# A change to a kernel

A Trainium2 kernel in raw Bass. Each change is traced through the code before it is run; then its result is given, and at the end why.

## The inputs

The reference program's inputs, by name, type and shape:

~~~text
L0_attn_x: float32 [1, 2048, 512]
L0_attn_ln1_g: float32 [512]
L0_attn_ln1_b: float32 [512]
L0_attn_ln2_g: float32 [512]
L0_attn_ln2_b: float32 [512]
L0_attn_tm_decay: float32 [512]
L0_attn_tm_first: float32 [512]
L0_attn_tm_mk: float32 [1, 1, 512]
L0_attn_tm_mv: float32 [1, 1, 512]
L0_attn_tm_mr: float32 [1, 1, 512]
L0_attn_Wk: float32 [512, 512]
L0_attn_Wv: float32 [512, 512]
L0_attn_Wr: float32 [512, 512]
L0_attn_Wo: float32 [512, 512]
L0_attn_cm_mk: float32 [1, 1, 512]
L0_attn_cm_mr: float32 [1, 1, 512]
L0_attn_Wkey: float32 [2048, 512]
L0_attn_Wval: float32 [512, 2048]
L0_attn_Wcr: float32 [512, 512]
L0_ffn_w_gate_up: float32 [4096, 512]
L0_ffn_w_down: float32 [512, 2048]
~~~

## The kernel

This version passes the check below. Parts that the changes do not touch are left out, as marked.

~~~python
from contextlib import ExitStack
import concourse.bass as bass
from concourse import mybir
ALU = mybir.AluOpType
ACT = mybir.ActivationFunctionType
F32 = mybir.dt.float32
F32R = mybir.dt.float32r
P = 128
H = 512
INNER = 2048
TOKENS = 2048
KT = H // P
BT = 512
BLOCKS = TOKENS // BT
SUBS = BT // P
# ... lines 16 to 27 left out
RING = 4
# ... lines 29 to 35 left out
PAIRS = BLOCKS // 2
KEY_UNITS = INNER // (2 * P)
GATE_UNITS = INNER // P
KEYS = PAIRS * KEY_UNITS
# ... lines 40 to 43 left out
SEVEN = 7
# ... lines 45 to 47 left out
B11, B21, B22, T4, T1, T2, T3 = range(SEVEN)
# ... lines 49 to 74 left out
def tiles_in(u, slot):
    first, last = (tiles_until(u - 1), tiles_until(u)) if u else (0, 0)
# ... lines 77 to 95 left out
VAL_PAIRS = 3
VAL_NEAR = KEY_UNITS
VAL_FAR = VAL_NEAR + VAL_PAIRS
VAL_PLAIN = VAL_FAR + VAL_PAIRS
VAL_CHUNKS = KEYS - VAL_FAR
VAL_STEPS = [(c, right) for c in range(VAL_PAIRS) for right in (B11, T1)]
# ... lines 102 to 108 left out
def val_kept(r):
    c, right = VAL_STEPS[r]
# ... lines 111 to 119 left out
VAL_GROUPS = [(r, r, m, None) for r in range(2 * VAL_PAIRS) for m in range(2)]
VAL_READ = len(VAL_GROUPS)
VAL_GROUPS += [(val_step(c, right), val_step(c, right), m, (b, f + m)) for c in range(VAL_PAIRS)
               for right, b, f in ((B21, 0, 0), (B22, 1, 0), (T2, 1, 0), (T4, 0, 2), (T3, 1, 2)) for m in range(2)]
VAL_SEVEN = len(VAL_GROUPS)
# ... lines 125 to 129 left out
def val_groups(u, gap):
    if VAL_NEAR < u <= VAL_FAR:
        first = 4 * (u - VAL_NEAR - 1)
        return {1: (first,), 3: (first + 1,), 4: (first + 2,), 6: (first + 3,)}.get(gap, ())
    if not VAL_FAR < u <= KEYS + 1:
        return ()
    gaps = VAL_GAPS["far" if u <= VAL_PLAIN else "plain" if u < KEYS else "turn" if u == KEYS else "last"]
    if u <= VAL_PLAIN:
        first = VAL_READ + 10 * (u - VAL_FAR - 1)
    else:
        first = VAL_SEVEN + (8 * (u - VAL_PLAIN - 1) if u <= KEYS else len(VAL_GROUPS) - VAL_SEVEN - sum(gaps))
    first += sum(gaps[:gap])
    return tuple(range(first, first + gaps[gap]))
def val_bank(g):
    r, m = VAL_GROUPS[g][0], VAL_GROUPS[g][2]
    c, right = VAL_STEPS[r]
    if g < VAL_READ:
        return 2 * (r % 2) + m
    if g < VAL_SEVEN:
        return 2 * ((c + (right in (B22, T4))) % 2) + m
    return 2 * ((VAL_PAIRS + (g - VAL_SEVEN) // 2) % 2) + m
# ... lines 151 to 155 left out
    return max((n for n in range(r) if slots[n] == slots[r]), default=None)
def val_last_in(slot, slots):
    return max(r for r in range(len(VAL_STEPS)) if slots[r] == slot)
# ... lines 159 to 169 stand in the diff
ROWS_UNIT = tuple(MOVE_UNIT[j] + 1 for j in range(BLOCKS))
SQUARE = 32
SQUARES = P // SQUARE
MOVED = 16 * SQUARES * SQUARES
GROUPS = 2 * (KEY_UNITS - 1)
GROUP_UNIT = FIRST[3] + 2
SIDE_MADE = (B11, T1, T3, T2, B21, B22, T4)
def side_made(kk, c):
    return SEVEN * kk + SIDE_MADE.index(c) + 1
PLAIN_MADE = (B11, T1, B21, B22)
PLAIN_ORDER = ((0, 0), (0, 2), (0, 3), (0, 1), (1, 0), (1, 1), (1, 2), (1, 3))
# ... lines 181 to 188 left out
def weights_of(u):
    return u % KEY_UNITS if is_key(u) else KEY_UNITS + (u - KEYS) % GATE_UNITS
# ... lines 191 to 199 left out
LOADED = 16
MIXES = {"r": 0, "k": 1, "v": 2, "cr": 3, "ck": 4}
def build(nc, x, x_feat, wts, wide, tall, down, sums_of, vectors, identity, out):
    x_blocks = x.rearrange("o (b s p) h -> (o b) p s h", p=P, s=SUBS)
    out_blocks = out.rearrange("o (b s p) h -> (o b) p s h", p=P, s=SUBS)
    with ExitStack() as ctx:
        def sb(name, shape, dt=F32):
            return ctx.enter_context(nc.sbuf_tensor(name, shape, dt))
        def sem(name):
            return ctx.enter_context(nc.semaphore(name))
# ... lines 210 to 218 left out
        stats2 = sb("stats2", [P, SUBS, 2])
# ... lines 220 to 222 left out
        rstd2 = sb("rstd2", [P, SUBS])
        offsets = sb("offsets", [P, 3, SUBS])
        offset1, offset2 = offsets[:, 0:2, :], offsets[:, 2, :]
# ... lines 226 to 229 left out
        AT_WEIGHTS = AT_OPERAND + BLOCKS * KT * 2 * TILE
        AT_FEAT = AT_WEIGHTS + 16 * 2 * TILE
        AT_RESID = AT_FEAT + BLOCKS * SUBS * TILE
        AT_MADE = AT_RESID + BLOCKS * SUBS * TILE
# ... lines 234 to 244 left out
        resid = at("resid", AT_RESID, [P, BLOCKS, SUBS, H])
        made = at("made", AT_MADE, [P, RING, BT])
        extra = at("extra", AT_STAGING, [P, 2, BT])
        e2 = at("e2", AT_E2, [P, BT])
        ROW = 2 * TILE
        LEFT = 2 * SEVEN * HALF * 4
# ... lines 251 to 256 left out
        tall_staged = [at("tall_staged0", AT_WEIGHTS + 8 * ROW + LEFT, [P, H]),
                       at("tall_staged1", AT_WEIGHTS + LEFT, [P, H])]
        right = at("right", AT_WEIGHTS + 4 * ROW, [P, 2, 2, 2, H], F32R)
        inner = at("inner", AT_FEAT, [P, 4, 2, 2, BT], F32R)
        fin = raw
# ... lines 262 to 323 left out
        def val_plain(r, n):
            right = VAL_STEPS[r][1]
# ... lines 326 to 344 left out
        const_done, offset_made = sem("const_done"), sem("offset_made")
        ln_moments, ln_stats, ln_var = sem("ln_moments"), sem("ln_stats"), sem("ln_var")
        ln_rstd, half_set = sem("ln_rstd"), sem("half_set")
# ... lines 348 to 369 left out
        silu_done, gated = sem("silu_done"), sem("gated")
# ... lines 371 to 373 left out
        x2_gated, x2_made, x2_moments = sem("x2_gated"), sem("x2_made"), sem("x2_moments")
        z3_ready, z3_turned, z3_moved = sem("z3_ready"), sem("z3_turned"), sem("z3_moved")
# ... lines 376 to 379 left out
        val_loaded = w_loaded[5:9]
        val_hi, val_lo, val_sum = sem("val_hi"), sem("val_lo"), sem("val_sum")
# ... lines 382 to 387 stand in the diff
        last_centred = sem("last_centred")
        side_sums, side_hi, side_lo = sem("side_sums"), sem("side_hi"), sem("side_lo")
# ... lines 390 to 395 left out
        used = {B11: p1, T3: p7, T2: p6, B21: p2, T1: p5, T4: p4, B22: p3}
        def silu_by(u, n):
            return (4 * u if is_key(u) else 4 * KEYS + 2 * (u - KEYS)) + n + 1
# ... lines 399 to 401 left out
        def _(sp):
# ... lines 403 to 405 left out
            def keep_x1(b):
                sp.wait_ge(x_onto[b], 16)
                sp.dma_start(kept_x1[b], resid[:, b]).then_inc(x1_kept[b], 16)
# ... lines 409 to 430 left out
            def load_tall(u):
                for t, g, i in right_tiles(u):
                    if t < 2:
                        sp.wait_ge(cr_psum, SUBS * BLOCKS)
                    elif KEYS <= u < KEYS + 2:
                        sp.wait_ge(val_lo, 2 * (val_step(VAL_PAIRS - 1, T3) + 1))
# ... lines 437 to 441 left out
                    sp.dma_start(tall_staged[i][:], tall[t]).then_inc(tall_loaded[i], 16)
# ... lines 443 to 470 left out
            def load_val_w(r):
# ... lines 472 to 476 left out
                sp.wait_ge(sum_kept, LOADED + 64 * min(VAL_STEPS[r][0] + 1, VAL_PAIRS))
                for n in range(2):
                    sp.wait_ge(right_kept[n], LOADED + 16 * right_kept_until(KEY_UNITS if r >= 2 * VAL_PAIRS else VAL_PAIRS, n))
                sp.dma_start(val_w[:, slot].bitcast(F32), kept_w[val_kept(r)]).then_inc(val_loaded[slot], 16)
            def keep_near(c):
                sp.wait_ge(silu_done, silu_by(VAL_NEAR + c, 3))
                sp.dma_start(kept_val[c, :, 0:2, :], made[:, 2:4, :]).then_inc(b12_kept, 16)
                sp.wait_ge(val_sum, 2 * (c + 1))
                sp.dma_start(kept_val[c, :, 2:4, :], extra[:]).then_inc(t1_kept, 16)
            def load_back(c):
                if c == 0:
                    sp.wait_ge(val_lo, 2 * 2 * VAL_PAIRS)
# ... lines 489 to 495 stand in the diff
                for n in range(2):
                    sp.dma_start(tall_staged[n][:], kept_val[c, :, n, :]).then_inc(b12_there, 16)
            def load_fin(j, s):
                if s >= 2:
                    sp.wait_ge(x2_made, SUBS * j + s - 1)
                else:
                    sp.wait_ge(combo_lo, 2 * SEVEN * (2 + j // 2))
                sp.dma_start(fin[j % 2][:, 2 * (s % 2), :], kept_gate[j][:, s, :]).then_inc(fin_loaded[j % 2][s % 2], 16)
                sp.dma_start(fin[j % 2][:, 2 * (s % 2) + 1, :], kept_x1[j][:, s, :]).then_inc(fin_loaded[j % 2][s % 2], 16)
            def move_norm3(j, sources):
# ... lines 506 to 508 left out
                squares, place_of = (turned, raw[j]) if j < PAIRS else (raw[j % 2], resid[:, j])
# ... lines 510 to 515 left out
            def keep_rows(n):
                if n < FIRST_BY_FEATURE:
                    sp.wait_ge(rows_moved, rows_until(n) + 3)
                else:
                    sp.wait_ge(ln_rstd, 2 * BLOCKS + n)
                    sp.wait_ge(ln_stats, SUBS * (2 * BLOCKS + n + 1) + n - FIRST_BY_FEATURE + 1)
                sp.dma_start(rows[n].rearrange("n (p s) -> p n s", s=SUBS), row_stats[:]).then_inc(rows_moved, 16)
            def load_rows(n):
                sp.wait_ge(rows_moved, rows_until(n + 1) - 16)
                if n >= FIRST_BY_FEATURE:
                    sp.wait_ge(z3_ready, SUBS * n)
# ... lines 527 to 529 left out
            def load_down(q):
                if q:
                    sp.wait_ge(down_lo, 2 * q)
                else:
                    sp.wait_ge(right_lo, 2 * (2 * KEY_UNITS - 1))
                sp.dma_start(side_quarters(0), down[q]).then_inc(down_loaded, 16)
            def load_plain():
                sp.wait_ge(p3, UNITS - 1)
                for i in range(2):
                    sp.dma_start(plain_staged[:, i, :], tall[2 * KEY_UNITS + GATE_UNITS - 2 + i]).then_inc(down_loaded, 16)
            for n in range(SUBS):
                sp.dma_start(resid[:, 0, n], x_blocks[0][:, n, :]).then_inc(x_first[n], 16)
            load(range(ITEM_R, ITEM_O))
            sp.dma_start(resid[:, 1], x_blocks[1]).then_inc(x_loaded[0], 16)
            load(range(ITEM_O, ITEM_CR))
            for b in range(2, BLOCKS):
                sp.dma_start(resid[:, b], x_blocks[b]).then_inc(x_loaded[b - 1], 16)
# ... lines 547 to 627 left out
        def _(pe):
# ... lines 629 to 773 left out
            def value_group(g):
# ... lines 775 to 793 left out
                for i in range(2):
                    hi, lo = (val_w[:, slot, i, part, m * P:(m + 1) * P] for part in range(2))
                    first, last = begins and i == 0, ends and i == 1
# ... lines 797 to 840 left out
            def plain_tiles():
# ... lines 842 to 851 left out
                first = [f for b, f in PLAIN_ORDER if b == 0]
# ... lines 853 to 969 left out
        def _(act):
# ... lines 971 to 978 left out
            def rest_of(kind, b, k):
# ... lines 980 to 987 left out
                act.activation(made_at(n + k)[:, 1:BT], A[k][:, 0:BT - 1], ACT.Identity,
                               bias=vec[:, beta, k:k + 1], scale=rest_g[:, m, k:k + 1]).then_inc(rest_part, 1)
            def rest_of_ck(b):
                act.wait_ge(t2_psum, KT * (b + 1))
                for k in range(KT):
# ... lines 993 to 996 left out
                    act.activation(held[:, b, k, 1:BT], A[k][:, 0:BT - 1], ACT.Identity, bias=vec[:, 3, k:k + 1],
                                   scale=rest_g[:, MIXES["ck"], k:k + 1]).then_inc(ck_rest, 1)
# ... lines 999 to 1014 left out
            def norm1(b):
                act.wait_ge(rows_moved, rows_until(b - PAIRS) + 3)
                for s in range(SUBS):
                    act.activation(resid[:, b, s, :], resid[:, b, s, :], ACT.Identity, bias=offset1[:, b % 2, s:s + 1],
                                   scale=rstd1[:, b, 1, s:s + 1]).then_inc(z1_ready, 1)
            def norm2(b):
# ... lines 1021 to 1023 left out
                for s in range(SUBS):
                    act.activation(held[:, b, s, :], resid[:, b, s, :], ACT.Identity, bias=offset2[:, s:s + 1],
                                   scale=rstd2[:, s:s + 1]).then_inc(z2_ready, 1)
# ... lines 1027 to 1071 left out
            def unit_left_hi(u, part):
                if part == 0:
                    act.wait_ge(quart_loaded, LOADED + 16 * (fresh_until(u) + 1))
# ... lines 1075 to 1078 left out
                    if u - 2 in FRESH:
                        act.wait_ge(left_kept[u % 2], LOADED + 16 * same_parity(FRESH, u - 2))
# ... lines 1081 to 1084 left out
            def unit_right_hi(u):
                for t, g, i in right_tiles(u):
                    act.wait_ge(tall_loaded[i], LOADED + 16 * (out_place(g) + 1))
                    if KEYS <= g < KEYS + 2:
                        act.wait_ge(val_done, val_done_with(val_last_in(2 * (g % 2) + i, WEIGHT_SLOT), 0))
                    elif g >= 2:
                        act.wait_ge(out_psum, 2 * SUBS * (out_place(g) - 1))
                        act.wait_ge(right_kept[g % 2], LOADED + 16 * right_kept_until(min(g - 1, KEY_UNITS), g % 2))
                    else:
                        act.wait_ge(cr_psum, SUBS * BLOCKS)
                    act.activation(right[:, g % 2, i, 0, :], tall_staged[i][:], ACT.Copy).then_inc(right_hi, 1)
            def combo_hi_of(stage, c):
# ... lines 1097 to 1100 left out
                if c in (T1, T2, T3, T4):
                    act.wait_ge(t_made, 8 * stage + 2 * ((T3, T1, T2, T4).index(c) + 1))
                elif stage == 0:
                    act.wait_ge(ck_made, 2 * KT)
                elif stage == 1:
                    act.wait_ge(raw_back, 32)
                elif stage == 2:
                    act.wait_ge(z3_moved, PAIRS * MOVED)
                else:
                    act.wait_ge(z3_ready, SUBS * BLOCKS)
                for k in range(2):
# ... lines 1112 to 1121 stand in the diff
                    act.wait_ge(val_done, val_done_with(val_before(r, INNER_SLOT), 1))
                else:
                    act.wait_ge(out_psum, KEY_OUT - SUBS * (VAL_RING - 1 - r))
                act.activation(val_at(r, i, 0), val_plain(r, n), ACT.Copy).then_inc(val_hi, 1)
            def value_begun(m, first):
                f, g, scale = (m, VAL_READ - 4 + m, 1.0) if first else (2 + m, VAL_READ - 2 + m, -1.0)
                act.wait_ge(val_done, g + 1)
                act.wait_ge(sum_kept, LOADED + 32 * SUMS)
                act.activation(resid[:, 2, f, :], A[val_bank(g)][:], ACT.Copy, scale=scale).then_inc(val_copied, 1)
            def value_key_tile(u, n, source):
# ... lines 1132 to 1135 left out
                elif u <= VAL_FAR:
                    c = u - VAL_NEAR
                    act.wait_ge(val_sum, 2 * c)
                    if b == 0:
                        act.wait_ge(val_lo, 2 * (val_step(c - 1, B11) + 1))
                    else:
# ... lines 1142 to 1148 stand in the diff
                if b == 0 or is_far(u):
# ... lines 1150 to 1155 stand in the diff
                    act.activation(resid[:, j, s, :], A[s][:], ACT.Copy).then_inc(kv_copied, 1)
            def sum_hi_of(n):
                act.wait_ge(sum_made, 4 * (n + 1))
                act.wait_ge(sum_kept, LOADED + 32 * n)
                act.activation(sum_hi[:], sum_plain[:], ACT.Copy).then_inc(sum_split, 1)
            def inner_hi_tile(n, h, i):
                if KEYS <= h // 2 < KEYS + 2:
                    act.wait_ge(val_done, val_done_with(val_last_in(h % 4, INNER_SLOT), 1))
                elif h >= 4:
                    act.wait_ge(out_psum, SUBS * (2 * out_place(h // 2) + h % 2 - 3))
                act.activation(inner[:, h % 4, i, 0, :], made_at(n), ACT.Copy).then_inc(inner_hi, 1)
            def key_tile(u, n, source):
# ... lines 1168 to 1173 left out
                act.activation(made_at(tile), source[:], ACT.Silu).then_inc(silu_done, 1)
# ... lines 1175 to 1178 left out
                act.wait_ge(silu_done, tile + 1)
                inner_hi_tile(tile, 2 * u + b, i)
            def gate_tile(u, b, source):
# ... lines 1182 to 1188 left out
                else:
                    kk = chunk_of(u) - LAST_CHUNK - 1
                    act.wait_ge(side_lo, side_made(kk, T4 if u % 2 else (T1, T3)[b]))
                act.activation(made_at(tile), source[:], ACT.Silu).then_inc(silu_done, 1)
            def side_hi_of(kk, c):
# ... lines 1194 to 1201 left out
                if c in (T1, T3, T2, T4):
                    act.wait_ge(side_sums, 4 * kk + (T1, T3, T2, T4).index(c) + 1)
# ... lines 1204 to 1206 left out
            def plain_hi_of(n):
# ... lines 1208 to 1210 left out
                act.activation(side_at(KEY_UNITS - 1, c, 0), plain_plain(c), ACT.Copy).then_inc(side_hi, 1)
            def down_hi_of(q):
# ... lines 1213 to 1217 left out
                act.wait_ge(down_loaded, LOADED + 16 * (q + 1))
# ... lines 1219 to 1221 left out
            def plain_right_hi():
                act.wait_ge(down_loaded, LOADED + 16 * (GROUPS + 2))
# ... lines 1224 to 1230 left out
            def last_unit(u):
                q, kk, odd = u - GROUP_UNIT, chunk_of(u - 1) - LAST_CHUNK, u % 2
                act.wait_ge(p1, u + 1)
                act.wait_ge(silu_done, silu_by(u - 1, 1))
# ... lines 1235 to 1262 left out
                if not odd:
                    side_hi_of(kk, T4)
                act.wait_ge(p3, u + 1)
                gate_tile(u, 1, Y)
            def unit(u):
                after = stage_of(u + 1) if u + 1 < UNITS and stage_start(u + 1) else None
                act.wait_ge(p1, u + 1)
                if u:
                    act.wait_ge(silu_done, silu_by(u - 1, 3 if is_key(u - 1) else 1))
# ... lines 1272 to 1277 left out
                if after is not None:
                    combo_hi_of(after, B11)
                if VAL_FAR < u <= VAL_PLAIN:
                    value_hi(val_step(u - VAL_FAR - 1, T2))
# ... lines 1282 to 1284 left out
                act.activation(seventh[:], V[:], ACT.Copy).then_inc(seventh_copied, 1)
                if VAL_NEAR < u <= VAL_FAR:
# ... lines 1287 to 1292 stand in the diff
                    combo_hi_of(stage_of(u), T4)
                    combo_hi_of(stage_of(u), B22)
                if after is not None:
                    combo_hi_of(after, T3)
                if u + 1 in FRESH:
                    unit_left_hi(u + 1, 0)
                if 0 < u < KEY_UNITS:
                    unit_right_hi(u)
                if VAL_FAR < u <= VAL_PLAIN:
                    value_hi(val_step(u - VAL_FAR - 1, T3))
                spread = u in FIRST[1:] or after is not None
                if u + 1 in FRESH and not spread:
# ... lines 1305 to 1310 stand in the diff
                elif is_key(u):
                    key_tile(u, 0, X)
                    if u == 0:
                        unit_right_hi(u)
                else:
                    if u == FIRST[3] + 1:
# ... lines 1317 to 1324 stand in the diff
                    down_hi_of(0)
                if after is not None:
# ... lines 1327 to 1329 left out
                if after is not None:
                    combo_hi_of(after, T1)
# ... lines 1332 to 1334 left out
                if SUM_UNIT <= u < SUM_UNIT + SUMS:
                    sum_hi_of(u - SUM_UNIT)
                tile_of = key_tile if u < KEY_UNITS else value_key_tile
# ... lines 1338 to 1344 left out
                    tile_of(u, 3, Y)
                else:
# ... lines 1347 to 1352 stand in the diff
            act.activation(table[:], minus_half[:, 0, 0:1], ACT.Sigmoid)
            act.wait_ge(vec_loaded, 16)
# ... lines 1355 to 1416 left out
        def _(dve):
# ... lines 1418 to 1488 left out
            def norm1_scaled(b, tiles):
                dve.wait_ge(rows_moved, rows_until(b - PAIRS + 1))
                for k in tiles:
                    dve.wait_ge(centred, KT * (b - PAIRS) + k + 1)
                    tile, bank_of = (t.rearrange("q (s p) -> q s p", s=SUBS) for t in (held[:, b - PAIRS, k, :], A[k][:]))
                    scale = extra[:, 1, :].rearrange("q (p s) -> q s p", s=SUBS)
# ... lines 1495 to 1540 left out
            def wkv_weight(b, tiles=range(KT)):
                for j in tiles:
# ... lines 1543 to 1546 left out
                    dve.tensor_tensor(gate, gate, e2[:], ALU.mult).then_inc(g_e2, 1)
                    dve.wait_ge(g_e2, n)
                    dve.wait_ge(e2_inv, n)
                    dve.tensor_tensor(gate, B[j][:], gate, ALU.mult).then_inc(g_done, 1)
            def gated_value(b):
                n = operand_at("y", b)
                for j in range(KT):
# ... lines 1554 to 1556 left out
                    dve.tensor_tensor(made_at(n + j), B[j][:], gate_tile_of(b, j), ALU.mult).then_inc(op_made, 1)
            def back_to_first(b):
                dve.reciprocal(back[:, b, :], rstd1[:, b, 1, :]).then_inc(back_part, 1)
                dve.wait_ge(back_part, b + 1)
                dve.tensor_tensor(back[:, b, :], rstd1[:, b, 0, :], back[:, b, :], ALU.mult).then_inc(back_ready, 1)
            def output(b, s):
# ... lines 1563 to 1565 left out
                dve.scalar_tensor_tensor(out=resid[:, b, s, :], in0=resid[:, b, s, :], scalar=back[:, b, s:s + 1],
                                         in1=B[s][:], op0=ALU.mult, op1=ALU.add).then_inc(x1_ready, 1)
            def norm2_moments(b, s):
                dve.wait_ge(x1_ready, SUBS * b + s + 1)
                dve.bn_stats(moments[:, s, :], resid[:, b, s, :]).then_inc(ln_moments, 1)
            def norm2_stats(b):
                dve.wait_ge(ln_rstd, nth_norm(2, b) - 1)
                norm_stats(nth_norm(2, b), None, stats2, moments_there=True)
            def norm2_offset(b):
                dve.wait_ge(ln_rstd, nth_norm(2, b))
                dve.scalar_tensor_tensor(out=offset2, in0=stats2[:, :, 0], scalar=-1.0, in1=rstd2[:],
                                         op0=ALU.mult, op1=ALU.mult).then_inc(offset_made, 1)
            def norm2(b):
                dve.wait_ge(ln_rstd, nth_norm(2, b))
# ... lines 1580 to 1583 left out
                for s in range(SUBS):
                    dve.tensor_scalar(held[:, b, s, :], resid[:, b, s, :], stats2[:, s, 0:1], rstd2[:, s:s + 1],
                                      ALU.subtract, ALU.mult).then_inc(z2_ready, 1)
            def sums(u):
                done = 4 * fresh_until(u)
                dve.wait_ge(quart_loaded, LOADED + 16 * (fresh_until(u) + 1))
# ... lines 1590 to 1595 left out
            def right_sums(stage):
                if stage == 0:
                    dve.wait_ge(item_lo[ITEM_CR // KT], KT)
                    dve.wait_ge(ck_made, 2 * KT)
                elif stage == 1:
# ... lines 1601 to 1607 stand in the diff
                raw0, raw1 = right_raw(stage, 0), right_raw(stage, 1)
                for k in range(2):
                    dve.tensor_tensor(extra[:, k, :], raw1[:, k + 2, :], raw1[:, k, :],
# ... lines 1611 to 1614 left out
            def first_chunk_right_lo():
                for i in range(2):
                    dve.wait_ge(right_hi, i + 1)
                    dve.tensor_tensor(right[:, 0, i, 1, :], tall_staged[i][:], right[:, 0, i, 0, :].bitcast(F32),
# ... lines 1619 to 1624 left out
            def make_t2(stage, tiles=range(2)):
                dve.wait_ge(combo_lo, 2 * (SEVEN * stage + made_place(stage, B11) + 1))
                dve.wait_ge(t_made, 8 * stage + 4)
                for k in tiles:
                    dve.tensor_tensor(combined(stage, T2, k), combined(stage, B22, k), combined(stage, T1, k),
                                      ALU.subtract).then_inc(t_made, 1)
            def make_t4(stage):
                dve.wait_ge(combo_lo, 2 * (SEVEN * stage + made_place(stage, B21) + 1))
                dve.wait_ge(t_made, 8 * stage + 6)
                for k in range(2):
                    dve.tensor_tensor(combined(stage, T4, k), combined(stage, B21, k), combined(stage, T2, k),
# ... lines 1636 to 1646 left out
            def make_x2(j, s):
                tile = resid[:, j, s, :]
                dve.wait_ge(fin_loaded[j % 2][s % 2], LOADED + 32 * (2 * (j // 2) + s // 2 + 1))
                if j < PAIRS:
                    dve.wait_ge(added, SUBS * (2 * KEY_UNITS - 2 + j) + s + 1)
                else:
                    dve.wait_ge(kv_copied, SUBS * (j - PAIRS + 1))
                dve.tensor_tensor(tile, tile, fin[j % 2][:, 2 * (s % 2), :], ALU.mult).then_inc(x2_gated, 1)
                dve.wait_ge(x2_gated, SUBS * j + s + 1)
                dve.tensor_tensor(tile, tile, fin[j % 2][:, 2 * (s % 2) + 1, :], ALU.add).then_inc(x2_made, 1)
            def x2_sums(j, s):
                dve.wait_ge(x2_made, SUBS * j + s + 1)
                dve.bn_stats(moments[:, s, :], resid[:, j, s, :]).then_inc(x2_moments, 1)
            def x2_stats(j):
                if j == BLOCKS - 1:
                    dve.wait_ge(rows_moved, rows_until(j) - 16)
                elif j:
                    dve.wait_ge(z3_ready, SUBS * j)
                for s in range(SUBS):
                    dve.wait_ge(x2_moments, SUBS * j + s + 1)
                    dve.bn_aggr(stats2[:, s, :], moments[:, s, :]).then_inc(ln_stats, 1)
                dve.wait_ge(ln_stats, SUBS * (2 * BLOCKS + j + 1) + max(j - PAIRS, 0))
# ... lines 1669 to 1679 stand in the diff
                    dve.transpose(raw[j % 2][:, :, s * P:(s + 1) * P],
                                  resid[:, j, s, :].rearrange("q (k t) -> q k t", k=KT)).then_inc(z3_turned, 1)
            def norm3_turned(j, s):
                if j:
                    dve.wait_ge(z3_moved, j * MOVED)
                else:
                    dve.wait_ge(left_lo, 2 * KEY_UNITS)
                    dve.wait_ge(left_hi, 2 * KEY_UNITS)
                dve.wait_ge(z3_ready, SUBS * j + s + 1)
                dve.transpose(turned[:, :, s * P:(s + 1) * P],
                              fin[j][:, s, :].rearrange("q (k t) -> q k t", k=KT)).then_inc(z3_turned, 1)
            def norm3_rows(j, k):
                dve.wait_ge(z3_moved, (j + 1) * MOVED)
                dve.wait_ge(rows_moved, rows_until(j + 1))
                tile, plain, mean, scale = rows_of(j, k)
                dve.tensor_tensor(tile, plain, mean, ALU.subtract).then_inc(last_centred, 1)
                dve.wait_ge(last_centred, k - KT // 2 + 1)
                dve.tensor_tensor(tile, tile, scale, ALU.mult).then_inc(z3_ready, 1)
            def last_norm(u, slot):
                for j in range(BLOCKS):
                    for piece in range(NORM_PIECES):
                        if piece_at(j, piece) == 2 * u + slot:
                            if piece < SUBS:
                                make_x2(j, piece)
                            if 0 < piece <= SUBS:
                                x2_sums(j, piece - 1)
                            if piece == SUBS:
                                x2_stats(j)
                                if j >= PAIRS:
                                    x2_turned(j)
                            if piece > SUBS and j != PAIRS:
# ... lines 1711 to 1718 stand in the diff
            def value_t1(c, n):
                if c:
                    dve.wait_ge(val_lo, 2 * (val_step(c - 1, T1) + 1))
                    dve.wait_ge(t1_kept, LOADED + 16 * c)
                else:
                    dve.wait_ge(combo_lo, 2 * (SEVEN + made_place(1, T3) + 1))
                dve.wait_ge(silu_done, silu_by(VAL_NEAR + c, 2 + n))
# ... lines 1726 to 1746 stand in the diff
                    g = VAL_READ - 2 + m
                    dve.wait_ge(val_done, g + 1)
                    dve.wait_ge(val_copied, PAIRS + m + 1)
                    for f in (m, 2 + m):
                        dve.tensor_tensor(resid[:, 3, f, :], A[val_bank(g)][:], resid[:, 2, m, :],
                                          ALU.add).then_inc(val_begun, 1)
            def value_add(u, gap):
                for g in val_groups(u, gap):
# ... lines 1755 to 1763 left out
                    tile = resid[:, 2 + b, f, :]
                    dve.tensor_tensor(tile, A[val_bank(g)][:], tile, ALU.add).then_inc(val_added, 1)
            def value_whole():
                dve.wait_ge(val_added, VAL_SEVEN - VAL_READ)
                dve.wait_ge(val_copied, 2 * PAIRS)
                for m in range(2):
                    tile = resid[:, 2, 2 + m, :]
                    dve.tensor_tensor(tile, tile, resid[:, 3, 2 + m, :], ALU.add).then_inc(kv_whole, 1)
            def weight_sums(n):
                a21, a11, a12, a22 = (sum_parts[:, n % 2, q, :] for q in range(4))
                s1, s2, s3, s4 = (sum_plain[:, q, :] for q in range(4))
                dve.wait_ge(sum_loaded[n % 2], LOADED + 16 * (n // 2 + 1))
                dve.wait_ge(sum_kept, LOADED + 32 * n)
# ... lines 1777 to 1782 left out
            def seed(u):
# ... lines 1784 to 1787 left out
                elif is_key(u - 1):
                    dve.wait_ge(silu_done, silu_by(u - 1, 1))
# ... lines 1790 to 1793 left out
            def gate(u, b):
                n = 2 * (u - KEYS) + b
                dve.wait_ge(silu_done, silu_by(u, b))
# ... lines 1797 to 1801 left out
                dve.tensor_tensor(tile, (Z, V)[b][:], tile, ALU.mult).then_inc(gated, 1)
            def side_sum(kk, c):
                dve.wait_ge(gated, 2 * (FIRST[3] + 2 * kk - KEYS) + (2 if c == T1 else 4))
                if c == T1:
                    if kk:
                        dve.wait_ge(side_lo, side_made(kk - 1, T2))
                    else:
                        dve.wait_ge(combo_lo, 2 * SEVEN * STAGE_COUNT)
                    dve.tensor_tensor(extra[:, 0, :], made[:, 1, :], made[:, 0, :], ALU.subtract).then_inc(side_sums, 1)
                elif c == T3:
                    dve.wait_ge(side_sums, 4 * kk + 1)
                    dve.tensor_tensor(made[:, 1, :], made[:, 3, :], made[:, 1, :], ALU.subtract).then_inc(side_sums, 1)
                elif c == T2:
                    if kk:
                        dve.wait_ge(side_lo, side_made(kk - 1, T4))
# ... lines 1817 to 1857 left out
            def last_unit(u):
# ... lines 1859 to 1881 left out
                if not odd:
                    side_sum(kk, T4)
# ... lines 1884 to 1890 left out
            def unit(u):
                after = stage_of(u + 1) if u + 1 < UNITS and stage_start(u + 1) else None
                far = u - VAL_FAR - 1 if VAL_FAR < u <= VAL_PLAIN else None
# ... lines 1894 to 1899 left out
                    value_begin()
                if u == VAL_PLAIN + 1:
# ... lines 1902 to 1907 stand in the diff
                    combo_lo_of(after, B11)
                if u > VAL_FAR:
                    value_add(u, 0)
                some(0)
                if after is not None:
                    make_t2(after, range(1))
                if far is not None:
                    value_sums(far, T4)
# ... lines 1916 to 1918 left out
                if u > VAL_FAR:
                    value_add(u, 2)
# ... lines 1921 to 1928 stand in the diff
                    dve.wait_ge(combo_lo, 2 * (SEVEN * 2 + made_place(2, T4) + 1))
                    combo_lo_of(2, B22)
                if stage_start(u) and u and u != FIRST[2]:
                    combo_lo_of(stage_of(u), T4)
# ... lines 1933 to 1950 left out
                if u in SUMS_UNIT and is_key(u):
                    right_sums(SUMS_UNIT.index(u))
                if SUM_UNIT <= u < SUM_UNIT + SUMS:
                    weight_sums(u - SUM_UNIT)
                if after is not None:
                    combo_lo_of(after, T2)
# ... lines 1957 to 1963 left out
                if after is not None:
                    make_t4(after)
                if u > VAL_FAR:
                    value_add(u, 6)
                some(3)
# ... lines 1969 to 1974 stand in the diff
                    value_t1(u - VAL_NEAR, 0)
            first_norm1()
# ... lines 1977 to 2069 left out
        def _(pool):
# ... lines 2071 to 2076 left out
            def x_added(b):
                pool.wait_ge(z2_ready, SUBS * (b + 1))
                pool.dma_start(resid[:, b], x_blocks[b], accum_op=ALU.add).then_inc(x_onto[b], 16)
# ... lines 2080 to 2090 left out
            def norm1(b):
                pool.wait_ge(ln_var, 2 * b if b < BLOCKS - 1 else 2 * b + 1)
                pool.tensor_tensor(rstd1[:, b], var_eps[:], minus_half[:], ALU.pow).then_inc(ln_rstd, 1)
            def norm(n):
                pool.wait_ge(ln_var, n + (2 if n == nth_norm(2, 0) else BLOCKS - 1))
                scale = row_stats[:, 1, :] if n >= 2 * BLOCKS + PAIRS else rstd2[:]
                pool.tensor_tensor(scale, var_eps[:, 0], minus_half[:, 0], ALU.pow).then_inc(ln_rstd, 1)
# ... lines 2098 to 2117 left out
            def norm3_rows(j, k):
                pool.wait_ge(z3_moved, (j + 1) * MOVED)
                pool.wait_ge(x2_made, SUBS * (j + 1))
                pool.wait_ge(rows_moved, rows_until(j + 1))
                tile, plain, mean, scale = rows_of(j, k)
                pool.tensor_tensor(tile, plain, mean, ALU.subtract).then_inc(centred, 1)
                pool.wait_ge(centred, KT * j + k + 1)
                pool.tensor_tensor(tile, tile, scale, ALU.mult).then_inc(z3_ready, 1)
            def load_left(u):
                if u - 2 in FRESH:
                    pool.wait_ge(left_kept[u % 2], LOADED + 16 * same_parity(FRESH, u))
# ... lines 2129 to 2132 left out
            def unit_right_lo(u):
                for t, g, i in right_tiles(u):
                    pool.wait_ge(right_hi, t + 1)
                    pool.tensor_tensor(right[:, g % 2, i, 1, :], tall_staged[i][:],
                                       right[:, g % 2, i, 0, :].bitcast(F32), ALU.subtract).then_inc(right_lo, 1)
# ... lines 2138 to 2141 left out
            def value_lo(r, tiles=range(2)):
                for n in tiles:
                    i = val_order(r)[n]
# ... lines 2145 to 2150 stand in the diff
                    pool.tensor_tensor(sum_lo[:, q, :], sum_plain[:, q, :], sum_hi[:, q, :].bitcast(F32),
                                       ALU.subtract).then_inc(sum_low, 1)
            def gated_lo(u):
# ... lines 2154 to 2159 left out
            def plain_lo_of(n):
                pool.wait_ge(side_hi, SEVEN * (KEY_UNITS - 1) + n + 1)
                c = PLAIN_MADE[n]
                pool.tensor_tensor(side_at(KEY_UNITS - 1, c, 1), plain_plain(c),
                                   side_at(KEY_UNITS - 1, c, 0).bitcast(F32), ALU.subtract).then_inc(side_lo, 1)
# ... lines 2165 to 2175 left out
            def last_unit(u):
# ... lines 2177 to 2182 left out
                else:
                    for c in (B11, T1) if odd else (T3, T2, B21, B22):
# ... lines 2185 to 2189 left out
                if not odd:
                    side_lo_of(kk, T4)
            def unit(u):
# ... lines 2193 to 2196 left out
                    load_left(u + 1)
                if u == KEYS:
                    value_lo(val_step(VAL_CHUNKS - 1, B22), range(1, 2))
# ... lines 2200 to 2205 stand in the diff
                    gated_lo(u - 1)
                if u == FIRST[3] + 1:
                    side_lo_of(0, B11)
                    side_lo_of(0, T1)
                    down_lo_of(0)
                if u == FIRST[2]:
                    combo_lo_of(2, T4, T1)
# ... lines 2213 to 2216 left out
                if 0 < u < KEY_UNITS:
# ... lines 2218 to 2223 left out
                    if 2 * u == piece_at(j, SUBS):
                        norm(2 * BLOCKS + j)
                if 0 <= u - ROWS_UNIT[PAIRS] < KT:
# ... lines 2227 to 2237 stand in the diff
                    value_lo(val_step(u - VAL_FAR, B21))
                    if u + 1 == FIRST[2]:
                        combo_lo_of(2, T1, B21)
# ... lines 2241 to 2331 left out
~~~

## The check

Each version is built for the chip and then run in the instruction-level simulator with its race detector on. The run must end, and the outputs must be finite and agree with the reference within bounds. A version can fail by a data race, a semaphore race, a deadlock, NaN or inf, wrong values, a read of memory that it has not written, or a refusal by the build. The simulator fills memory that was never written with NaN and refuses most reads of bytes that still belong to an earlier tile. The race detector takes semaphore waits and drains, with what follows from them, as order. Queue order serves between TensorE's matmuls and transposes, except in the row-tile case below; on another engine it does not order a compute instruction's write after an earlier compute instruction's read, whatever the distance. It also counts as data races, when nothing orders them, two engines on one PSUM bank and 32-partition quadrant, reads included; two matmuls from different row tiles of one tiling mode into one bank and quadrant; and two Pool instructions in which different Q7 cores both read or both write the same 16 partitions, the cores being counted from each operand's start partition. A wait on an engine's compute instruction covers its earlier compute instructions. Most reads of SBUF or PSUM bytes last written under another tensor's name are refused, padding included.

## Change 1, to the kernel above

~~~diff
--- before.py
+++ after.py
@@ -159,11 +159,11 @@
 SUM_UNIT = 2
 SUMS = 2 * VAL_PAIRS
 NORM_PIECES = 7
-FIRST_PIECE = (2 * (KEY_UNITS + 1), 2 * (KEY_UNITS + 2) + 1, 2 * (KEYS + 2) + 1, 2 * (KEYS + 6) + 1)
+FIRST_PIECE = (2 * (KEY_UNITS + 1), 2 * (KEY_UNITS + 2) + 1, 2 * (KEYS + 1) + 1, 2 * (KEYS + 6) + 1)
 def piece_at(j, piece):
     if j >= PAIRS:
         return FIRST_PIECE[j] + 2 * piece + (2 if piece > SUBS else 0)
-    return FIRST_PIECE[j] + (min(piece, SUBS + 1) if j else piece)
+    return FIRST_PIECE[j] + (min(piece, SUBS + 1) if j else piece + (piece == SUBS + 1))
 def piece_unit(j, piece):
     return piece_at(j, piece) // 2
 MOVE_UNIT = tuple(piece_unit(j, NORM_PIECES - 1 if j < PAIRS else SUBS) + 1 for j in range(BLOCKS))
@@ -382,6 +382,7 @@
         b12_kept, t1_kept, val_there = w_loaded[9], w_loaded[16], w_loaded[17]
         val_done, val_copied, val_begun, val_added = (sem("val_done"), sem("val_copied"), sem("val_begun"),
                                                       sem("val_added"))
+        val_three = sem("val_three")
         kv_whole, kv_turned, kv_copied = sem("kv_whole"), sem("kv_turned"), sem("kv_copied")
         b12_there = w_loaded[18]
         centred, rows_moved = sem("centred"), sem("rows_moved")
@@ -489,7 +490,7 @@
                     sp.wait_ge(right_lo, 2 * KEY_UNITS - 2)
                 else:
                     sp.wait_ge(val_lo, 2 * (val_step(c - 1, T3) + 1))
-                    sp.wait_ge(val_sum, 2 * VAL_PAIRS + 6 * c)
+                    sp.wait_ge(val_sum, 2 * VAL_PAIRS + 4 * c)
                 sp.wait_ge(b12_kept, LOADED + 16 * VAL_PAIRS)
                 sp.wait_ge(t1_kept, LOADED + 16 * VAL_PAIRS)
                 sp.dma_start(extra[:], kept_val[c, :, 2:4, :]).then_inc(val_there, 16)
@@ -1112,10 +1113,12 @@
                     act.activation(combo[:, c, k, 0, :], combined(stage, c, k), ACT.Copy).then_inc(combo_hi, 1)
             def value_hi(r):
                 for n, i in enumerate(val_order(r)):
-                    if VAL_STEPS[r][1] in (T1, T2, T3, T4):
-                        c, right = VAL_STEPS[r]
+                    c, right = VAL_STEPS[r]
+                    if right == T3:
+                        act.wait_ge(val_three, 2 * c + n + 1)
+                    elif right in (T1, T2, T4):
                         act.wait_ge(val_sum, 2 * c + n + 1 if right == T1 else
-                                    2 * VAL_PAIRS + 6 * c + 2 * (T2, T4, T3).index(right) + n + 1)
+                                    2 * VAL_PAIRS + 4 * c + 2 * (T2, T4).index(right) + n + 1)
                     value_hi_tile(r, n, i)
             def value_hi_tile(r, n, i):
                 if r >= VAL_RING:
@@ -1142,7 +1145,8 @@
                         act.wait_ge(b12_kept, LOADED + 16 * c)
                 else:
                     c = u - VAL_FAR
-                    act.wait_ge(val_sum, 2 * VAL_PAIRS + 6 * min(c, VAL_PAIRS))
+                    act.wait_ge(val_sum, 2 * VAL_PAIRS + 4 * min(c, VAL_PAIRS))
+                    act.wait_ge(val_three, 2 * min(c, VAL_PAIRS))
                     last = (T4 if c <= VAL_PAIRS else B21) if b == 0 else B22
                     act.wait_ge(val_lo, 2 * (val_step(c - 1, last) + 1))
                 act.activation(made_at(tile), source[:], ACT.Silu).then_inc(silu_done, 1)
@@ -1150,6 +1154,11 @@
                     right = (B11, None) if is_near(u) else (B21, B22)
                     act.wait_ge(silu_done, silu_by(u, n))
                     value_hi_tile(val_step(u - (VAL_NEAR if is_near(u) else VAL_FAR), right[b]), n % 2, i)
+            def norm3(j):
+                act.wait_ge(offset_made, PAIRS + j + 1)
+                for s in range(SUBS):
+                    act.activation(fin[j][:, s, :], resid[:, j, s, :], ACT.Identity, bias=offset2[:, s:s + 1],
+                                   scale=rstd2[:, s:s + 1]).then_inc(z3_ready, 1)
             def value_turned(j):
                 act.wait_ge(kv_turned, SUBS * (j - PAIRS + 1))
                 for s in range(SUBS):
@@ -1287,6 +1296,8 @@
                     value_hi(val_step(u - VAL_NEAR - 1, T1))
                 if VAL_FAR < u <= VAL_PLAIN:
                     value_hi(val_step(u - VAL_FAR - 1, T4))
+                if u == VAL_FAR + 2:
+                    norm3(1)
                 if KEYS < u <= FIRST[3]:
                     gated_hi(u - 1)
                 if stage_start(u) and u:
@@ -1305,6 +1316,8 @@
                     unit_left_hi(u + 1, 1)
                 if after is not None:
                     combo_hi_of(after, T2)
+                if u == KEYS + 1:
+                    value_turned(PAIRS)
                 act.wait_ge(p2, u + 1)
                 if is_near(u) or is_far(u):
                     value_key_tile(u, 0, X)
@@ -1317,8 +1330,6 @@
                         side_hi_of(0, B11)
                         side_hi_of(0, T1)
                     gate_tile(u, 0, X)
-                if u == KEYS + 1:
-                    value_turned(PAIRS)
                 if KEYS <= u < FIRST[3]:
                     unit_right_hi(u)
                 if u == FIRST[3] + 1:
@@ -1347,6 +1358,8 @@
                     gate_tile(u, 1, Y)
                 if u == KEYS + 1:
                     value_turned(PAIRS + 1)
+                if u == VAL_FAR:
+                    norm3(0)
             act.dma_start(ident[:], identity).then_inc(ident_loaded, 16)
             act.dma_start(vec[:], vectors).then_inc(vec_loaded, 16)
             act.wait_ge(half_set, 1)
@@ -1601,7 +1614,7 @@
                     dve.wait_ge(raw_back, 32)
                 elif stage == 2:
                     dve.wait_ge(z3_moved, PAIRS * MOVED)
-                    dve.wait_ge(val_sum, 2 * VAL_PAIRS + 6 * VAL_PAIRS)
+                    dve.wait_ge(val_sum, 2 * VAL_PAIRS + 4 * VAL_PAIRS)
                     dve.wait_ge(val_lo, 2 * (val_step(VAL_PAIRS - 1, T2) + 1))
                 else:
                     dve.wait_ge(z3_ready, SUBS * BLOCKS)
@@ -1669,11 +1682,11 @@
                 if j >= PAIRS:
                     dve.tensor_copy(row_stats[:, 0, :], stats2[:, :, 0]).then_inc(ln_stats, 1)
                 dve.tensor_scalar(var_eps[:, 0], stats2[:, :, 1], EPS, None, ALU.add).then_inc(ln_var, 1)
-            def norm3(j, s):
-                dve.wait_ge(ln_rstd, 2 * BLOCKS + j)
-                dve.wait_ge(x2_made, SUBS * (j + 1))
-                dve.tensor_scalar(fin[j % 2][:, s, :], resid[:, j, s, :], stats2[:, s, 0:1], rstd2[:, s:s + 1],
-                                  ALU.subtract, ALU.mult).then_inc(z3_ready, 1)
+            def norm3_offset(j):
+                dve.wait_ge(ln_rstd, 2 * BLOCKS + j + 1)
+                dve.wait_ge(z3_ready, SUBS * j)
+                dve.scalar_tensor_tensor(out=offset2, in0=stats2[:, :, 0], scalar=-1.0, in1=rstd2[:],
+                                         op0=ALU.mult, op1=ALU.mult).then_inc(offset_made, 1)
             def x2_turned(j):
                 dve.wait_ge(x2_made, SUBS * (j + 1))
                 for s in range(SUBS):
@@ -1711,8 +1724,6 @@
                                 tiles = range(2 * (piece - SUBS - 1), 2 * (piece - SUBS))
                                 if j < PAIRS:
                                     for n in tiles:
-                                        norm3(j, n)
-                                    for n in tiles:
                                         norm3_turned(j, n)
                                 else:
                                     norm3_rows(j, KT // 2 + piece - SUBS - 1)
@@ -1726,21 +1737,17 @@
                 dve.tensor_tensor(extra[:, n, :], made[:, 2 + n, :], made[:, 1 - n, :],
                                   ALU.subtract).then_inc(val_sum, 1)
             def value_sums(c, right):
-                first = 2 * VAL_PAIRS + 6 * c
+                first = 2 * VAL_PAIRS + 4 * c
                 for n in range(2):
                     if right == T2:
                         dve.wait_ge(val_there, LOADED + 16 * (c + 1))
                         dve.wait_ge(silu_done, silu_by(VAL_FAR + c, 2 + n))
                         dve.tensor_tensor(extra[:, n, :], made[:, 2 + n, :], extra[:, n, :],
                                           ALU.subtract).then_inc(val_sum, 1)
-                    elif right == T4:
+                    else:
                         dve.wait_ge(val_sum, first + n + 1)
                         dve.wait_ge(val_lo, 2 * (val_step(c, B21) + 1))
                         dve.tensor_tensor(made[:, 1 - n, :], made[:, 1 - n, :], extra[:, n, :],
-                                          ALU.subtract).then_inc(val_sum, 1)
-                    else:
-                        dve.wait_ge(b12_there, LOADED + 32 * (c + 1))
-                        dve.tensor_tensor(tall_staged[n][:], made[:, 2 + n, :], tall_staged[n][:],
                                           ALU.subtract).then_inc(val_sum, 1)
             def value_begin():
                 for m in range(2):
@@ -1902,6 +1909,8 @@
                     value_whole()
                 if far is not None:
                     value_sums(far, T2)
+                if u == VAL_FAR + 2:
+                    norm3_offset(1)
                 if u == FIRST[3] + 1:
                     side_sum(0, T1)
                 if after is not None:
@@ -1921,8 +1930,6 @@
                 if after is not None:
                     make_t2(after, range(1, 2))
                     combo_lo_of(after, T3)
-                if far is not None:
-                    value_sums(far, T3)
                 if u + 1 in FRESH and u > 1 and u != FIRST[2] + 1:
                     sums(u + 1)
                 if u == FIRST[2]:
@@ -1969,6 +1976,8 @@
                 if after is not None and after != 2:
                     combo_lo_of(after, T1)
                 last_norm(u, 1)
+                if u == VAL_FAR:
+                    norm3_offset(0)
                 if u in SUMS_UNIT and not is_key(u):
                     right_sums(SUMS_UNIT.index(u))
                 if is_near(u):
@@ -2145,6 +2154,12 @@
                     pool.wait_ge(val_hi, 2 * r + n + 1)
                     pool.tensor_tensor(val_at(r, i, 1), val_plain(r, n), val_at(r, i, 0).bitcast(F32),
                                        ALU.subtract).then_inc(val_lo, 1)
+            def value_three(c):
+                for n in range(2):
+                    pool.wait_ge(b12_there, LOADED + 32 * (c + 1))
+                    pool.wait_ge(silu_done, silu_by(VAL_FAR + c, 2 + n))
+                    pool.tensor_tensor(tall_staged[n][:], made[:, 2 + n, :], tall_staged[n][:],
+                                       ALU.subtract).then_inc(val_three, 1)
             def sum_lo_of(n):
                 pool.wait_ge(sum_split, n + 1)
                 for q in (slice(0, 2), slice(2, 4)):
@@ -2200,6 +2215,7 @@
                 if VAL_NEAR < u <= VAL_FAR:
                     value_lo(val_step(u - VAL_NEAR - 1, T1))
                 if VAL_FAR < u <= VAL_PLAIN:
+                    value_three(u - VAL_FAR - 1)
                     for which in (T2, T4, T3):
                         value_lo(val_step(u - VAL_FAR - 1, which))
                 if KEYS < u <= FIRST[3]:
@@ -2227,11 +2243,11 @@
                     norm3_rows(PAIRS, u - ROWS_UNIT[PAIRS])
                 if 0 <= u - ROWS_UNIT[BLOCKS - 1] < KT // 2:
                     norm3_rows(BLOCKS - 1, u - ROWS_UNIT[BLOCKS - 1])
-                if SUM_UNIT <= u < SUM_UNIT + SUMS:
-                    sum_lo_of(u - SUM_UNIT)
                 if u < KEY_UNITS:
                     for n in range(4):
                         inner_lo_tile(4 * u + n, 2 * u + KEY_TILES[n][0], KEY_TILES[n][1])
+                if SUM_UNIT <= u < SUM_UNIT + SUMS:
+                    sum_lo_of(u - SUM_UNIT)
                 if is_near(u):
                     value_lo(val_step(u - VAL_NEAR, B11))
                 if is_far(u):
~~~

### Trace

1. The diff in order.
 - `FIRST_PIECE[2]` goes from 2*(KEYS+2)+1 to 2*(KEYS+1)+1. For j=0, piece 5 moves one slot later.
 - A new semaphore `val_three` is made.
 - The T3 sum moves from DVE (`val_sum`) to Pool (`value_three`, `val_three`). It still writes `tall_staged`. Every `6 * c` becomes `4 * c`, in `load_back`, `value_hi`, `value_key_tile`, `right_sums` and `value_sums`.
 - ScalarE gains `norm3(j)`, which writes `fin[j]`, reads `resid`, `offset2` and `rstd2`, and increments `z3_ready`. It is called after unit 11 and inside unit 13. DVE's `norm3(j, s)` becomes `norm3_offset(j)`, which writes `offset2` and increments `offset_made`.
 - `value_turned(PAIRS)` moves ahead of the `p2` wait.
 - Pool's `sum_lo_of` moves behind `inner_lo_tile`.

2. Constants: P=128, SUBS=4, BLOCKS=4, PAIRS=2, KEY_UNITS=8, KEYS=16, VAL_NEAR=8, VAL_FAR=11, VAL_PLAIN=14, MOVED=256. Pieces of j=0: 18, 19, 20, 21, 22, then 18+5+1=24 and 18+6=24. Pieces of j=1: 21 to 25, then 26 and 26. Pieces of j=2 start at 35, which is unit 17 slot 1. So `x2_stats(0)` runs at 22 (unit 11, slot 0), `x2_stats(1)` at 25 (unit 12, slot 1), the turning of j=0 at 24 (unit 12, slot 0) and that of j=1 at 26 (unit 13, slot 0).

3. T3 counts. `val_sum` now has 6 from `value_t1`, then 4 per chunk: T2 gives 6+4c+1 and +2, T4 gives +3 and +4. `value_hi` asks `2 * VAL_PAIRS + 4 * c + 2 * (T2, T4).index(right) + n + 1`. At c=0, T2 asks 7 and 8 and T4 asks 9 and 10. At c=2, T4 asks 17 and 18, and the last value is 18, the total `right_sums(2)` wants. The counts match.

4. Could Pool's T3 sum collide with its neighbours? Its inputs are covered by `b12_there, LOADED + 32 * (c + 1)` and `silu_done, silu_by(VAL_FAR + c, 2 + n)`. Its output is read by ScalarE after `val_three, 2 * c + n + 1`. The next load into `tall_staged` waits `val_lo, 2 * (val_step(c - 1, T3) + 1)`, a later Pool instruction, which covers the sum. `made[:, 2:4]` is rewritten only after `val_three, 2 * min(c, VAL_PAIRS)`. DVE's T4 sum writes only `made[:, 0:2]`. Both operands and the output are in SBUF, legal for Pool. This closes.

5. Can Pool's `value_three` stall its own T2 work? It needs the reload of `tall_staged`, sent directly after the reload of `extra` that T2 also needs, and the `silu_done` values of the previous unit. Neither comes from a later Pool instruction in the printed lines.

6. The new norm on DVE: at the end of unit 11, `if u == VAL_FAR: norm3_offset(0)`, whose first line is `dve.wait_ge(ln_rstd, 2 * BLOCKS + j + 1)`, so 9 for j=0. The deleted `norm3` waited `ln_rstd, 2 * BLOCKS + j`, so 8, for the same `rstd2`. Which number does Pool's `norm(8)` give on completion?

7. The count of `ln_rstd` follows from the numbering.
 - `norm2_stats` waits `nth_norm(2, b) - 1` before it refills the statistics, and `norm2` waits `nth_norm(2, b)` before it reads `rstd2`. Ordinals are therefore one-based, and a norm's own increment brings `ln_rstd` to its ordinal.
 - Pool's `norm(n)` waits `ln_var` at n+3. Pool's `norm1(b)` waits 2, 4, 7 for b=1, 2, 3, which is two increments per block plus one of an interleaved second norm. That interleaved norm waits n+2 = 5, so n=3, after norm1 of blocks 1 and 2.
 - Before the third norm, then: 3 first norms and 4 second norms, 7 in all, with 6+4=10 increments of `ln_var`. The third norm of j=0 is ordinal 8, and its `ln_var` wait is 11, exactly 10+1.
 - Block 0's first norm is not in this numbering.

8. Might `ln_rstd` hold an extra increment, say from block 0 in the left-out Pool lines, so that `norm(8)` brings it to 9? Then the old DVE wait for 8 would be met before `rstd2` was written, `norm2` would be one short in the same way, and `keep_rows`, which waits `ln_rstd, 2 * BLOCKS + n` before it sends the row scale, would send before the pow. All those readers use the ordinal itself, and the version before the change passes the race detector. So after `norm(8)` the value is 8.

9. What brings it to 9? `norm(9)`, for j=1, on Pool. It waits `ln_var` at 9+3=12. The twelfth increment is the `var_eps` line at the end of `x2_stats(1)`, on DVE in unit 12, slot 1. DVE issues in program order and stands at the end of unit 11 in `norm3_offset(0)`. The Trainium skill (PSUM page) states that VectorE's queue is strict FIFO, so unit 12's work cannot overtake the wait.

10. A second link closes the same circle. `x2_stats(1)` also waits `z3_ready, SUBS * j`, which is 4. Those four come from ScalarE's `norm3(0)`, which waits `offset_made, PAIRS + j + 1`, the increment of the very offset that DVE has not issued. Even apart from queue order, DVE's offset 0 needs the rstd of j=1, which needs statistics of j=1, which need `norm3(0)`, which needs offset 0.

11. For j=1 the wait is for 10, in unit 13. That is `norm(10)`, of j=2, whose `x2_stats(2)` sits at 35+8=43, unit 21. It would block in the same way.

12. Other engines: ScalarE stops in `norm3(0)` at the end of unit 11. TensorE and Pool then run out of inputs. No other printed instruction increments `ln_rstd` from 8 to 9.

13. Remaining places, briefly. `norm3_turned(0, s)` waits `z3_ready, s + 1`, which would cover ScalarE's writes of `fin[0]`. `norm3` reads `resid` and `rstd2` behind `offset_made`, which follows `ln_rstd` and so `ln_var` and `x2_made`. The count of earlier `offset_made` increments is in left-out lines. Pool's overwrite of `rstd2` for j=1 lies behind `z3_ready` at 4 through `x2_stats(1)`. `value_turned(PAIRS)` before the `p2` wait depends on `kv_turned`; its TensorE place is left out. The moved `sum_lo_of` waits only `sum_split` in its printed lines.

14. Weighing: T3's move closes by its counts. The wait for `ln_rstd` at 9 cannot be met, on every schedule, because its producer lies behind it on the same DVE queue. The residual doubt is an increment of `ln_rstd` in left-out lines, against which steps 7 and 8 speak. The forecast is a deadlock at the end of unit 11.

Verdict before the run: it deadlocks (chance of passing: 10 in 100).

### Result

The version deadlocked.

~~~text
DeadlockException: Deadlock detected!
simulate(): machine quiescent with 20 timeline(s) still parked — deadlock:
  core 0 I-10531: parked on SemWait { wait: SyncWait { sync_type: semaphore, id: 155, ant_name: Some("ln_rstd"), wait_mode: sem_ge_imm, wait_value: Some(9), wait_reg: None }, receive_overhead_ns: 11 }
  core 0 I-12449: parked on SemWait { wait: SyncWait { sync_type: semaphore, id: 221, ant_name: Some("val_hi"), wait_mode: sem_ge_imm, wait_value: Some(17), wait_reg: None }, receive_overhead_ns: 35 }
  core 0 I-3334: parked on SemWait { wait: SyncWait { sync_type: semaphore, id: 225, ant_name: Some("val_copied"), wait_mode: sem_ge_imm, wait_value: Some(3), wait_reg: None }, receive_overhead_ns: 12 }
  core 0 I-393: parked on SemWait { wait: SyncWait { sync_type: semaphore, id: 224, ant_name: Some("val_done"), wait_mode: sem_ge_imm, wait_value: Some(16), wait_reg: None }, receive_overhead_ns: 0 }
[cut]
~~~

## Trying a fix

Steps 6 to 9 found this fault. The message's `ln_rstd` wait for 9 is `norm3_offset(0)`'s `2 * BLOCKS + j + 1`, whereas `norm(8)` supplies 8. Step 11's wait for 10 shares the expression. Dropping `+ 1` restores both ordinals; the other three printed waits are downstream, and the message is cut.

~~~diff
--- before.py
+++ after.py
@@ -1684,5 +1684,5 @@
                 dve.tensor_scalar(var_eps[:, 0], stats2[:, :, 1], EPS, None, ALU.add).then_inc(ln_var, 1)
             def norm3_offset(j):
-                dve.wait_ge(ln_rstd, 2 * BLOCKS + j + 1)
+                dve.wait_ge(ln_rstd, 2 * BLOCKS + j)
                 dve.wait_ge(z3_ready, SUBS * j)
                 dve.scalar_tensor_tensor(out=offset2, in0=stats2[:, :, 0], scalar=-1.0, in1=rstd2[:],
~~~

The offsets for j=0 and j=1 now wait for 8 and 9, which their own norms supply, and each `rstd2` write remains ordered before its reader. The offset increments then release `norm3` on ScalarE. Two risks rest on left-out lines: the earlier total of `offset_made`, and the place of `norm(9)` on Pool relative to the T4 work of unit 13. A second fault there could now show, but the repair is more likely to pass. Chance of passing: 72 in 100.

The patched version passed the check.

The run confirms `2 * BLOCKS + j` for both offsets, 8 and 9, and shows no second fault; the patched version was not run on a chip. The patch cures the fault, adds no order and gives up no part of the change. That the other three waits are "downstream" is a likely reading resting on left-out lines, as do the forecast's two risks, neither of which showed. No other printed place needs mending.

## Why change 1 failed

A strict FIFO queue cannot pass a wait whose producer needs work that stands behind the wait. Here the producer is Pool's `norm(9)`, and the twelfth `ln_var` increment it needs stands behind DVE's wait; this comes from the code's order and the Trainium skill (VectorE queue, PSUM page). Before the change, the deleted `norm3` asked for the norm's own ordinal, whose `ln_var` increment DVE had already issued. A chip would hang too, since the Trainium skill's page on debugging hangs names unsatisfiable semaphore waits as a cause; not run on hardware.

The trace in hindsight. Steps 6 to 10 decided it: the ordinal recounted from the `ln_var` waits, and the wait placed ahead of the DVE work that its producer needs. Step 14 is wrong to put the producer itself on the DVE queue: `norm(9)` runs on Pool, as step 9 says. Step 8 argued about increments in left-out Pool lines; the run's message confirms that the higher count is not reached, and the pass under the race detector supports the ordinal. Step 13 left open the earlier `offset_made` count and the place of `kv_turned`'s TensorE work; the patched version keeps both, so the simulator finds neither at fault. ScalarE stopping in `norm3(0)`, step 12, is not visible in the message and stays likely.

To carry over. When a wait is written or its threshold changes, work out which producer instruction brings the semaphore to that value, and check that it does not depend on work queued behind the wait on the same engine.
